# A change to a kernel

A Trainium2 kernel in raw Bass. Each change is traced through the code before it is run; then its result is given, and at the end why.

## The inputs

From the reference program:

~~~python
kernel_name = 'mk_adj_preln_d4_adj_r2_356be4'
~~~

The reference program's inputs, by name, type and shape:

~~~text
x: float32 [2048, 512]
adj: float32 [2048, 2048]
L0_gnn_W_seq: float32 [512, 512]
L0_gnn_a1: float32 [32]
L0_gnn_a2: float32 [32]
L0_gnn_W_out: float32 [512, 512]
L0_gnn_b_out: float32 [512]
L1_gnn_W: float32 [8, 512, 64]
L1_gnn_a1: float32 [8, 64]
L1_gnn_a2: float32 [8, 64]
L1_gnn_W1: float32 [256, 512]
L1_gnn_b1: float32 [256]
L1_gnn_W2: float32 [128, 256]
L1_gnn_b2: float32 [128]
L1_gnn_W3: float32 [256, 128]
L1_gnn_b3: float32 [256]
L1_gnn_W4: float32 [512, 256]
L1_gnn_b4: float32 [512]
L2_gnn_adj_scaling_factor: float32 []
L2_gnn_weight: float32 [512, 512]
L2_gnn_wgt_alpha: float32 []
L2_gnn_act_alpha: float32 []
L2_gnn_act_alpha2: float32 []
~~~

## The kernel

This version passes the check below. Parts that the changes do not touch are left out, as marked.

~~~python
from contextlib import ExitStack, contextmanager
import numpy as np
import concourse.bass as bass
from concourse import mybir
ALU = mybir.AluOpType
ACT = mybir.ActivationFunctionType
AXX = mybir.AxisListType.X
dt = mybir.dt
F32, F16, BF16, U8, I8, I32, FP8 = dt.float32, dt.float16, dt.bfloat16, dt.uint8, dt.int8, dt.int32, dt.float8e4
ds = bass.ds
P = 128
N, D = 2048, 512
NT = N // P
KT = D // P
CH = 4
NC = NT // CH
CW = CH * P
# ... lines 18 to 25 left out
def every(eng, start, end, step):
    with eng.Fori(start // step, end // step) as r:
# ... lines 28 to 52 left out
    def sb(name, shape, dtype):
        return ctx.enter_context(nc.sbuf_tensor(name, shape, dtype))
# ... lines 55 to 60 left out
def prepare(nc, k):
    with ExitStack() as ctx:
        sb, pb, sem = scope(nc, ctx)
        stage = [sb(f"stage{s}", [P, N], F32) for s in range(4)]
        a8 = [sb(f"a8_{s}", [P, N], U8) for s in range(2)]
        wl = [sb(f"wl{i}", [P, KT, D], F32) for i in range(2)]
        av = sb("av", [P, 4, D], F32)
        prod = [sb(f"prod{b}", [P, KT, D], F32) for b in range(2)]
# ... lines 69 to 74 left out
        turned, made, cnt, emp = sem("adj_turned"), sem("a8_made"), sem("edges_counted"), sem("empty_made")
# ... lines 76 to 80 left out
        def _(sp):
            def tiles(c):
                for s in range(CH):
                    sp.wait_ge(turned, 4 * c + (s - 3))
# ... lines 85 to 94 left out
            sp.dma_start(k.X[:], k.x.rearrange("(t p) n -> p t n", p=P)).then_inc(x_in, 16)
            for i, ap in enumerate((k.s_adj, k.s_wgt, k.s_act, k.s_act2)):
                sp.dma_start(k.scal[:, i:i + 1], ap.unsqueeze(0).to_broadcast([P, 1])).then_inc(sc_in, 16)
            with sp.Fori(2, NC) as c:
                tiles(c)
        @block.gpsimd
        def _(pool):
            pool.memset(k.ident[:], 0.0).then_inc(setup, 1)
# ... lines 103 to 106 left out
            for m in (k.ident, k.identb):
                pool.affine_select(out=m[:], in_=m[:], compare_op=ALU.not_equal, fill=1.0, base=0,
                                   pattern=[[-1, P]], channel_multiplier=1).then_inc(ready, 1)
            for c in range(NC):
# ... lines 111 to 113 left out
                for v in ((), (0,), (1,), (2, 3))[c]:
                    if v == 0:
                        pool.wait_ge(wl_in, 96)
                    if v >= 2:
                        pool.wait_ge(folded, KT * (v - 1))
                    pool.tensor_tensor(prod[v % 2][:], wl[v // 2][:], av[:, v, :].unsqueeze(1).to_broadcast([P, KT, D]),
# ... lines 120 to 124 left out
        def _(act):
            def tile(c, s, first):
                act.wait_ge(adj_in[s], 16 * c + 16)
                if not (first and s < 2):
                    act.wait_ge(a8_out[s % 2], 32 * c + 16 * (s // 2))
                act.activation(a8[s % 2][:], stage[s][:], ACT.Copy, scale=EDGE,
# ... lines 131 to 133 left out
            with act.Fori(1, NC) as c:
# ... lines 135 to 137 left out
        def _(pe):
            pe.wait_ge(ready, 4)
            with pe.Fori(0, NC) as c:
                for s in range(CH):
                    pe.wait_ge(adj_in[s], 16 * c + 16)
                    taken.free(pe, 4 * c + s)
                    for j in range(NT):
                        last = pe.transpose(adj_ps[:, (s % 2) * 4 + j // 4, (j % 4) * P:(j % 4 + 1) * P],
                                            stage[s][:, j * P:(j + 1) * P], k.ident[:])
                    last.then_inc(turned, 1)
            taken.over(pe, NT - 1)
            for q in range(NC):
                for j in range(NT):
                    last = pe.matmul(adj_ps[:, q, :], onesb[:], k.AT8[:, j, q * CW:(q + 1) * CW].bitcast(FP8),
# ... lines 152 to 154 left out
        def _(dve):
            taken.fill(dve)
            dve.memset(k.wab[:], 0.0).then_inc(cleared, 1)
            def fold(c):
# ... lines 159 to 163 left out
                for f in range(KT):
                    dve.tensor_reduce(k.wab[:, i, f, 32 * j:32 * j + H],
                                      prod[c % 2][:, f, :].rearrange("p (h d) -> p h d", h=H), AXX, ALU.add).then_inc(folded, 1)
            for c in range(NC):
                for s in range(CH):
                    dve.wait_ge(turned, 4 * c + s + 1)
                    dve.tensor_scalar(k.AT8[:, :, CW * c + P * s:CW * c + P * (s + 1)],
                                      adj_ps[:, (s % 2) * 4:(s % 2) * 4 + 4, :].rearrange("p b (j r) -> p (b j) r", r=P),
                                      EDGE, None, ALU.mult).then_inc(taken.sem, 1)
                    if c >= 2:
                        if c == 2 and s == 0:
                            dve.wait_ge(x_in, 16)
                        for t in range(2 * (CH * (c - 2) + s), 2 * (CH * (c - 2) + s) + 2):
                            dve.bn_stats(k.bn6[:, t, :], k.X[:, t, :]).then_inc(x_stat, 1)
# ... lines 178 to 180 left out
            fold(NC - 2)
            fold(NC - 1)
            for q in range(NC):
                dve.wait_ge(cnt, q + 1)
                dve.tensor_scalar(k.empty[:, q * CW:(q + 1) * CW], adj_ps[:, q, :], 0.0, EDGE, ALU.is_equal,
                                  ALU.mult).then_inc(emp, 1)
            dve.wait_ge(made, NT)
            dve.tensor_scalar(k.ecol[:, 0:NT], k.rowcnt[:], 0.0, None, ALU.is_equal).then_inc(emp, 1)
            dve.wait_ge(emp, NC + 1)
            dve.tensor_scalar(k.ecol[:, NT:2 * NT], k.ecol[:, 0:NT], -1.0, 1.0, ALU.mult, ALU.add)
# ... lines 191 to 194 left out
def ln_finish(k, act, dve, s_var, s_sd, did=None):
# ... lines 196 to 199 left out
    dve.tensor_scalar(k.rv[:], k.mv[:, :, 1], EPS, None, ALU.add).then_inc(s_var, 1)
# ... lines 201 to 204 left out
def newton(dve, did, r, v, tmp):
    did(dve.tensor_tensor(tmp, r, r, ALU.mult))
    did(dve.tensor_tensor(tmp, tmp, v, ALU.mult))
    did(dve.tensor_scalar(tmp, tmp, -0.5, 1.5, ALU.mult, ALU.add))
    did(dve.tensor_tensor(r, r, tmp, ALU.mult))
LN_STEPS = 6
def project(nc, k, i):
    H = k.heads[i]
    with ExitStack() as ctx:
        sb, pb, sem = scope(nc, ctx)
        w = sb(f"pw{i}", [P, KT, D], F32)
        h = [sb(f"ph{i}_{s}", [P, D], F32) for s in range(2)]
        hT = [sb(f"phT{i}_{s}", [P, KT, CW], F32) for s in range(2)]
        hs = sb(f"phs{i}", [P, NC, KT], F32)
        hb = sb(f"phb{i}", [P, KT, P], F32)
        psT = [pb(f"ppsT{i}_{s}", [P, KT, P]) for s in range(2)]
        psV = [pb(f"ppsV{i}_{s}", [P, D]) for s in range(2)]
        psR = [pb(f"ppsR{i}_{s}", [P, CW]) for s in range(2)]
# ... lines 223 to 225 left out
        t_done = sem(f"p_turned{i}")
# ... lines 227 to 235 left out
        else:
            wt = sb("wt", [P, KT, D], F32)
            sq = sb("wt_squares", [P, KT * D], F32)
            st = sb("wstat", [P, 8], F32)
# ... lines 240 to 245 left out
        def _(sp):
            sp.dma_start(w[:], k.w[i].rearrange("(k p) n -> p k n", p=P)).then_inc(w_in, 16)
            if i == 0:
# ... lines 249 to 251 left out
                with sp.Fori(0, NC - 1) as c:
                    for s in range(CH):
                        sp.wait_ge(s8_diag, 4 * c + (s + 1))
                        sp.dma_start(k.s8_dram[ds(CW * c + P * s, P), :], S8[s][:]).then_inc(s8_out[s], 16)
                    for s in range(CH):
                        sp.wait_ge(s8_out[s], 16 * c + 16)
                        sp.wait_ge(s8_deg, 4 * c + (s + 1))
                        sp.dma_start(S8[s][:], k.a8_dram[ds(CW * c + (CW + P * s), P), :]).then_inc(s8_in[s], 16)
                for s in range(CH):
                    sp.wait_ge(s8_diag, NT - CH + s + 1)
                    sp.dma_start(k.s8_dram[N - CW + P * s:N - CW + P * (s + 1), :], S8[s][:]).then_inc(s8_out[s], 16)
                for s in range(CH):
                    sp.wait_ge(s8_out[s], 16 * NC)
# ... lines 265 to 268 left out
        def _(act):
# ... lines 270 to 272 left out
            def norm_to(t, b):
                if not (isinstance(t, int) and t < 2):
                    act.wait_ge(t_done, t - 1)
                    passed(act, act_passed)
                act.activation(h[b][:], k.X[:, ds(t, 1), :].rearrange("p t n -> p (t n)"), ACT.Relu,
                               bias=k.nmr[:, ds(t, 1)], scale=k.rstd[:, ds(t, 1)]).then_inc(h_ready, 1)
            def values(t, b):
                act.wait_ge(v_ready, t + 1)
                act.activation(k.V[:, ds(t, 1), :].rearrange("p t n -> p (t n)"), psV[b][:], ACT.Copy).then_inc(v_taken.sem, 1)
            def degrees(t, s):
                act.wait_ge(s8_diag, t + 1)
                if not (isinstance(t, int) and t == 0):
                    act.wait_ge(deg_moved, t)
                passed(act, act_passed)
                act.activation(junk[:], S8[s][:].bitcast(FP8), ACT.Copy, accum_out=dsum[:]).then_inc(s8_deg, 1)
                act.wait_ge(s8_deg, t + 1)
                passed(act, act_passed)
                act.activation(k.deg[:, ds(t, 1)], dsum[:], ACT.Copy).then_inc(deg_moved, 1)
            def chunk(c):
                for s in range(CH):
                    t = CH * c + s
                    if not (isinstance(c, int) and c == NC - 1 and s >= 2):
                        norm_to(t + 2, s % 2)
                    if i == 0 and not (isinstance(c, int) and c == 0 and s == 0):
# ... lines 297 to 300 left out
            for c in range(NC):
                if i == 1 and c == 2:
                    act.wait_ge(wsteps, 2)
                    act.activation(sq[:], wflat, ACT.Square, accum_out=st[:, 2:3]).then_inc(wsq, 1)
                chunk(c)
            if i == 1:
                act.wait_ge(wsteps, 3)
                act.activation(st[:, 4:5], st[:, 3:4], ACT.Sqrt).then_inc(wroot, 1)
# ... lines 309 to 311 left out
        def _(dve):
# ... lines 313 to 315 left out
            if i == 0:
                dve.tensor_scalar(I4[:], k.ident[:], 4.0, None, ALU.mult, saturate=False).then_inc(i4, 1)
                dve.wait_ge(i4, 1)
            def symmetric(c, s):
# ... lines 320 to 323 left out
                dve.tensor_tensor(a, a, k.AT8[:, ds(t, 1), :].rearrange("p t n -> p (t n)").bitcast(FP8), ALU.add,
                                  saturate=False).then_inc(s8_sum, 1)
                dve.wait_ge(s8_sum, t + 1)
                dve.tensor_tensor(b, b, I4[:], ALU.add, saturate=False).then_inc(s8_diag, 1)
            def chunk(c, b):
                for s in range(CH):
                    t = 4 * c + s
                    dve.wait_ge(t_done, t + 1)
                    if s == 0 and c >= 2:
                        dve.wait_ge(r_ready, c - 1)
                    dve.tensor_copy(hT[b][:, :, s * P:(s + 1) * P], psT[s % 2][:]).then_inc(hT_taken.sem, 1)
                    if i == 0 and c + s:
                        symmetric(*divmod(CH * c + s - 1, CH))
                if i == 0 and c == NC - 1:
# ... lines 338 to 341 left out
                if i == 1:
                    hT_taken.over(dve, 4 * c + 3)
                    dve.tensor_reduce(hs[:, ds(c, 1), :].rearrange("p c k -> p (c k)"), hT[b][:], AXX, ALU.add).then_inc(s_ms, 1)
                dve.wait_ge(r_ready, c + 1)
                dve.tensor_copy(k.arow[0:H, ds(CW * c, CW)], psR[b][0:H, :])
                dve.tensor_copy(k.brow[0:H, ds(CW * c, CW)], psR[b][32:32 + H, :]).then_inc(r_taken.sem, 1)
            if i == 1:
                quantise = Chain(dve, wsteps)
                dve.wait_ge(w2_in, 16)
                dve.tensor_reduce(st[:, 0:1], wflat, AXX, ALU.add).then_inc(wsum, 1)
            for c in range(NC):
                chunk(c, c % 2)
                if i == 1 and c == 1:
                    dve.wait_ge(wtot, 1)
                    quantise(dve.tensor_scalar(st[:, 1:2], psW[:, 0:1], 1.0 / (D * D), None, ALU.mult))
                    quantise(dve.tensor_scalar(wflat, wflat, st[:, 1:2], None, ALU.subtract))
                if i == 1 and c == 3:
                    dve.wait_ge(wtot, 2)
                    quantise(dve.tensor_scalar(st[:, 3:4], psW[:, 1:2], 1.0 / (D * D - 1), None, ALU.mult))
            if i == 1:
                dve.wait_ge(s_ms, NC)
                dve.tensor_tensor(hs[:, 0:2, :], hs[:, 0:2, :], hs[:, 2:4, :], ALU.add).then_inc(s_ms, 1)
                dve.wait_ge(s_ms, NC + 1)
                dve.tensor_tensor(hs[:, 0, :], hs[:, 0, :], hs[:, 1, :], ALU.add).then_inc(s_ms, 1)
                dve.wait_ge(s_ms, NC + 2)
                for f in range(KT):
                    dve.tensor_scalar(hb[:, f, :], k.ones[:], hs[:, 0, f:f + 1], 1.0 / N, ALU.mult, ALU.mult).then_inc(s_ms, 1)
                dve.wait_ge(wroot, 1)
                quantise(dve.reciprocal(st[:, 5:6], st[:, 4:5]))
                quantise(dve.reciprocal(st[:, 6:7], k.scal[:, 1:2]))
                quantise(dve.tensor_scalar(wflat, wflat, st[:, 5:6], st[:, 6:7], ALU.mult, ALU.mult))
                quantise(dve.tensor_scalar(wflat, wflat, 1.0, -1.0, ALU.min, ALU.max))
                quantise(dve.tensor_scalar(wflat, wflat, 7.0, MAGIC, ALU.mult, ALU.add))
                quantise(dve.tensor_scalar(k.wq[:].rearrange("p k n -> p (k n)"), wflat, -MAGIC, None, ALU.add))
                dve.wait_ge(m_ready, 1)
                dve.tensor_copy(k.meanV[:], psV[0][:])
        @block.tensor
        def _(pe):
            pe.wait_ge(w_in, 16)
            def turn(c, s):
                t = 4 * c + s
                pe.wait_ge(h_ready, t + 1)
                hT_taken.free(pe, t)
                for f in range(KT):
                    last = pe.transpose(psT[s % 2][:, f, :], h[s % 2][:, f * P:(f + 1) * P], k.ident[:])
                last.then_inc(t_done, 1)
            def values(c, s, b):
# ... lines 389 to 391 left out
                for f in range(KT):
                    last = pe.matmul(psV[s % 2][:], hT[b][:, f, s * P:(s + 1) * P], w[:, f, :], start=(f == 0), stop=(f == KT - 1))
                last.then_inc(v_ready, 1)
            for c in range(NC):
                b = c % 2
                turn(c, 0)
                for s in range(CH):
                    if s + 1 < CH:
                        turn(c, s + 1)
                    values(c, s, b)
                r_taken.free(pe, c)
                for f in range(KT):
                    last = pe.matmul(psR[b][0:64, :], k.wab[:, i, f, :], hT[b][:, f, :], start=(f == 0), stop=(f == KT - 1))
                last.then_inc(r_ready, 1)
                if i == 1 and c in (0, 2):
                    pe.wait_ge(wsum if c == 0 else wsq, 1)
                    pe.matmul(psW[:, c // 2:c // 2 + 1], k.ones[:], st[:, c:c + 1], start=True, stop=True).then_inc(wtot, 1)
            if i == 1:
                v_taken.over(pe, NT - 1)
                pe.wait_ge(s_ms, NC + 2 + KT)
                for f in range(KT):
                    last = pe.matmul(psV[0][:], hb[:, f, :], w[:, f, :], start=(f == 0), stop=(f == KT - 1))
                last.then_inc(m_ready, 1)
def factors(nc, k, i):
    H = k.heads[i]
    with ExitStack() as ctx:
        sb, pb, sem = scope(nc, ctx)
# ... lines 419 to 426 left out
        s_d, s_e, s_z, s_t, s_o, s_b = (sem(f"f_{n}{i}") for n in ("dve", "exp", "zero", "turned", "out", "rows"))
# ... lines 428 to 437 left out
        def _(dve):
# ... lines 439 to 442 left out
            did(dve.tensor_scalar(t0[:], k.arow[0:H, :], mx[:, 0:1], 1.0 - SLOPE, ALU.add, ALU.mult))
# ... lines 444 to 455 left out
        def _(act):
            act.wait_ge(s_z, 1)
            act.wait_ge(s_d, 3)
            act.activation(f4[64:64 + H, :], k.brow[0:H, :], ACT.Exp, bias=mx[:, 1:2]).then_inc(s_e, 1)
            act.activation(f4[96:96 + H, :], k.brow[0:H, :], ACT.Exp, bias=mx[:, 2:3], scale=SLOPE).then_inc(s_e, 1)
            act.wait_ge(s_d, 6)
            act.activation(f4[0:H, :], t1[:], ACT.Exp).then_inc(s_e, 1)
            act.activation(f4[32:32 + H, :], t2[:], ACT.Exp).then_inc(s_e, 1)
        @block.tensor
        def _(pe):
            pe.wait_ge(s_b, 2)
            for t in range(NT):
                last = pe.transpose(ps2[:, t, :], f2[:, t * P:(t + 1) * P], k.ident[0:64, 0:64])
            last.then_inc(s_t, 1)
            pe.wait_ge(s_e, 4)
            for t in range(NT):
                last = pe.transpose(ps4[:, t, :], f4[:, t * P:(t + 1) * P], k.ident[:])
            last.then_inc(s_t, 1)
def attend(nc, k, i):
# ... lines 475 to 484 left out
    with ExitStack() as ctx:
        sb, pb, sem = scope(nc, ctx)
# ... lines 487 to 490 left out
        S = 3 if len(cg) < G else 2
# ... lines 492 to 507 left out
        def started(n, lag=0):
            return not isinstance(n, int) or n >= lag
        def running(n, lag=0):
            return not isinstance(n, int) or lag <= n < LAST + lag
# ... lines 512 to 529 left out
        def _(act):
            def hi(h, b):
# ... lines 532 to 534 left out
                act.activation(pair[b][:, :, 0:S:S - 1, 0, :], vf[:], ACT.Copy).then_inc(v_hi, 1)
            def take(n, m, g, u):
# ... lines 537 to 539 left out
                act.activation(raw[u][:, 2 * g:2 * g + 2].rearrange("p t s l w -> p t (s l w)"),
                               ps[:, 2 * g:2 * g + 2, 0:4 * W], ACT.Copy).then_inc(out_ps.sem, 1)
            def step(n, j, h, head):
                u = j % U
                for g in range(G):
                    if running(n):
# ... lines 546 to 550 left out
                        for jt in range(g * GT + on_dve[g], (g + 1) * GT):
                            last = act.activation(neg[u][:, jt, :].bitcast(I8), abc[u][:], ACT.Sign,
                                                  bias=k.bc[:, 0, jt, ds(head, 1)])
# ... lines 554 to 564 left out
        def _(dve):
# ... lines 566 to 572 left out
            def step(n, j, h, head):
# ... lines 574 to 609 left out
                if running(n, 2):
                    out_ps.over(dve, G * (n - 2) + G - 1)
                    r = raw[u][:].rearrange("p t s l w -> p (t s) l w")
                    dve.scalar_tensor_tensor(r[:, :, 0, :], r[:, :, 1, :], 1.0 / LO, r[:, :, 0, :], ALU.mult,
                                             ALU.add).then_inc(merged, 1)
# ... lines 615 to 622 left out
        def _(pool):
            def scale(h):
                if started(h, 1):
                    pool.wait_ge(v_lo, h)
                for s in range(2):
                    col = k.cc[:, s, :, ds(h, 1)]
                    pool.tensor_tensor(vf[:, :, s, 0:DH], k.V[:, :, ds(h * DH, DH)], col.to_broadcast([P, NT, DH]), ALU.mult)
# ... lines 630 to 634 left out
            def step(n, j, h, head):
                u = j % U
                v = 1 - u
                if running(n, 3):
# ... lines 639 to 646 left out
                    pool.tensor_tensor(tot[:], r[:, :, 0, 0, :], r[:, :, 1, 0, :], ALU.add).then_inc(summed, 1)
                if u == 1 and running(n) and h:
                    rest(head + 1, 1 - j // 2)
                for g in k.on_pool[i]:
                    if running(n):
# ... lines 652 to 654 left out
                        pool.tensor_tensor(pos[u][:].bitcast(I32)[:, q:q + GT],
                                           k.AT8[:].bitcast(I32)[:, sl, u * HW // 4:(u + 1) * HW // 4],
                                           neg[u][:].bitcast(I32)[:, sl], ALU.add).then_inc(pos_pool, 1)
                if running(n, 3):
                    pool.wait_ge(inverted, n - 2)
                    pool.tensor_tensor(k.V[:, v * IT:(v + 1) * IT, ds((head - 1 - v) * DH, DH)], tot[:, :, 0:DH],
# ... lines 661 to 709 left out
def finish0(nc, k):
    with ExitStack() as ctx:
        sb, pb, sem = scope(nc, ctx)
        w = sb("wout", [P, KT, D], F32)
        bias = sb("bout", [P, D], F32)
        o = [sb(f"o0_{s}", [P, D], F32) for s in range(2)]
        oT = [sb(f"o0T_{s}", [P, KT, P], F32) for s in range(2)]
        z = [sb(f"z0_{s}", [P, D], F32) for s in range(2)]
        e = [sb(f"e0_{s}", [P, D], F32) for s in range(2)]
        psT = [pb(f"o_psT{s}", [P, KT, P]) for s in range(2)]
        psO = [pb(f"o_psO{s}", [P, D]) for s in range(2)]
        w_in, x_in, x_out = sem("o_w_in"), sem("o_x_in"), sem("o_x_out")
        o_copied, t_done, p_done, z_made, m_made, x_made, st_made = (
            sem(f"o_{n}") for n in ("copied", "turned", "product", "z", "m", "x", "stats"))
# ... lines 724 to 727 left out
        def _(sp):
            sp.dma_start(w[:], k.w_out.rearrange("(k p) n -> p k n", p=P)).then_inc(w_in, 16)
            sp.dma_start(bias[:], k.b_out.unsqueeze(0).to_broadcast([P, D])).then_inc(w_in, 16)
            sp.dma_start(k.X[:], k.x.rearrange("(t p) n -> p t n", p=P)).then_inc(x_in, 16)
            with sp.Fori(0, NC) as c:
                sp.wait_ge(x_made, 4 * c + 4)
                sp.dma_start(k.x1_dram[ds(CW * c, CW), :].rearrange("(t p) n -> p t n", p=P),
                             k.X[:, ds(4 * c, 4), :]).then_inc(x_out, 16)
            sp.wait_ge(x_out, 16 * NC)
        @block.gpsimd
        def _(pool):
            def tile(c, s, first):
                t = 4 * c + s
                if not (first and s < 2):
                    pool.wait_ge(t_done, t - 1)
                pool.tensor_copy(o[s % 2][:], k.V[:, ds(t, 1), :].rearrange("p t n -> p (t n)")).then_inc(o_copied, 1)
            for s in range(CH):
                tile(0, s, True)
            with pool.Fori(1, NC) as c:
# ... lines 747 to 749 left out
        def _(pe):
            pe.wait_ge(w_in, 32)
            def turn(c, s):
                t = 4 * c + s
                pe.wait_ge(o_copied, t + 1)
                oT_taken.free(pe, t)
                for f in range(KT):
                    last = pe.transpose(psT[s % 2][:, f, :], o[s % 2][:, f * P:(f + 1) * P], k.ident[:])
                last.then_inc(t_done, 1)
            def product(c, s):
                t = 4 * c + s
                oT_taken.over(pe, t)
                z_free(pe, c, s)
                for f in range(KT):
                    last = pe.matmul(psO[s % 2][:], oT[s % 2][:, f, :], w[:, f, :], start=(f == 0), stop=(f == KT - 1))
                last.then_inc(p_done, 1)
            def z_free(pe, c, s):
                if not (isinstance(c, int) and s < 2):
                    pe.wait_ge(z_made, 4 * c + (s - 1))
            def chunk(c):
                turn(c, 0)
                for s in range(CH):
                    if s + 1 < CH:
                        turn(c, s + 1)
                    product(c, s)
            chunk(0)
            with pe.Fori(1, NC) as c:
                chunk(c)
        @block.scalar
        def _(act):
            oT_taken.fill(act)
            e_taken.fill(act)
            def expo(c, s):
                t = 4 * c + s
                act.wait_ge(m_made, t + 1)
                act.activation(e[s % 2][:], e[s % 2][:], ACT.Exp).then_inc(e_taken.sem, 1)
            def chunk(c, first):
                for s in range(CH):
                    t = 4 * c + s
                    act.wait_ge(t_done, t + 1)
                    if not (first and s < 2):
                        act.wait_ge(p_done, t - 1)
                    act.activation(oT[s % 2][:], psT[s % 2][:], ACT.Copy).then_inc(oT_taken.sem, 1)
                    if s:
                        expo(c, s - 1)
                expo(c, CH - 1)
            chunk(0, True)
            with act.Fori(1, NC) as c:
                chunk(c, False)
        @block.vector
        def _(dve):
            dve.wait_ge(w_in, 32)
            dve.wait_ge(x_in, 16)
            def tile(c, s, first):
                t = 4 * c + s
                x = k.X[:, ds(t, 1), :].rearrange("p t n -> p (t n)")
                dve.wait_ge(p_done, t + 1)
                dve.tensor_tensor(z[s % 2][:], psO[s % 2][:], bias[:], ALU.add).then_inc(z_made, 1)
                dve.wait_ge(z_made, t + 1)
                dve.tensor_scalar(e[s % 2][:], z[s % 2][:], 0.0, None, ALU.min).then_inc(m_made, 1)
                e_taken.over(dve, t)
                dve.scalar_tensor_tensor(z[s % 2][:], z[s % 2][:], 0.0, e[s % 2][:], ALU.max, ALU.add).then_inc(r_made, 1)
                dve.wait_ge(r_made, t + 1)
                dve.scalar_tensor_tensor(x, z[s % 2][:], -1.0, x, ALU.add, ALU.add).then_inc(x_made, 1)
                dve.wait_ge(x_made, t + 1)
                dve.bn_stats(k.bn6[:, ds(t, 1), :].rearrange("p t n -> p (t n)"), x).then_inc(st_made, 1)
            for s in range(CH):
                tile(0, s, True)
            with dve.Fori(1, NC) as c:
                for s in range(CH):
                    tile(c, s, False)
            aggregate(dve, k, st_made)
def aggregate(dve, k, st_made):
    dve.wait_ge(st_made, NT)
    for t in range(NT):
        dve.bn_aggr(k.mv[:, t, :], k.bn6[:, t, :])
def finish1(nc, k):
    with ExitStack() as ctx:
        sb, pb, sem = scope(nc, ctx)
        w1 = sb("w1", [P, 4, 256], F32)
        w2 = sb("w2", [P, 2, P], F32)
        w3 = sb("w3", [P, 256], F32)
        w4 = sb("w4", [P, 2, D], F32)
        b1, b2, b3 = sb("b1", [P, 2], F32), sb("b2", [P, 1], F32), sb("b3", [P, 2], F32)
        b4 = sb("b4", [P, D], F32)
# ... lines 835 to 841 stand in the diff
        z = sb("m_z", [P, D], F32)
        psT = [pb(f"m_psT{s}", [P, KT, P]) for s in range(2)]
        psM = [pb(f"m_psM{s}", [P, CW]) for s in range(2)]
        psO = [pb(f"m_psO{s}", [P, D]) for s in range(CH)]
        w_in, x_in, st_made, x_made = sem("m_w_in"), sem("m_x_in"), sem("m_stats"), sem("m_x")
        steps, e_made, en_made, t_done = sem("m_steps"), sem("m_exp"), sem("m_enc"), sem("m_turned")
        layer, relu, p_done, z_made = sem("m_layer"), sem("m_relu"), sem("m_product"), sem("m_z")
# ... lines 849 to 855 stand in the diff
                             (w3[:], k.m_w3), (w4[:], k.m_w4.rearrange("(k p) n -> p k n", p=P)), (b1[:], k.m_b1),
                             (b2[:], k.m_b2), (b3[:], k.m_b3), (b4[:], k.m_b4.unsqueeze(0).to_broadcast([P, D]))):
                sp.dma_start(dst, src).then_inc(w_in, 16)
            sp.dma_start(k.X[:], k.x1_dram[:].rearrange("(t p) n -> p t n", p=P)).then_inc(x_in, 16)
            sp.dma_start(k.AT8[:], k.at8_dram).then_inc(at8_in, 16)
            sp.wait_ge(at8_in, 16)
        @block.vector
# ... lines 863 to 962 stand in the diff
        h = [sb(f"q_h{s}", [P, D], F32) for s in range(2)]
        xq = [sb(f"q_x{s}", [P, D], BF16) for s in range(2)]
        qT = [sb(f"q_T{s}", [P, KT, P], BF16) for s in range(2)]
        y = [sb(f"q_y{s}", [P, D], F32) for s in range(2)]
        psT = [pb(f"q_psT{s}", [P, KT, 2 * P], BF16) for s in range(2)]
        psS = [pb(f"q_psS{s}", [P, D]) for s in range(2)]
        s_var, s_sd, s_ln, s_sc = sem("q_var"), sem("q_sd"), sem("q_ln"), sem("q_scalars")
        h_ready, h_steps, x_ready, t_done, s_done, y_steps, y_first = (
            sem(f"q_{n}") for n in ("h", "h_steps", "x", "turned", "support", "y_steps", "y_first"))
        qT_made = sem("q_T_made")
        block = ctx.enter_context(nc.Block())
        @block.vector
        def _(dve):
            ln_finish(k, None, dve, s_var, s_sd, Chain(dve, s_ln))
            did = Chain(dve, s_sc)
            sc = k.scal
            did(dve.reciprocal(sc[:, 8:12], sc[:, 0:4]))
            did(dve.tensor_scalar(sc[:, 4:5], sc[:, 2:3], 1.0 / 15, None, ALU.mult))
            did(dve.tensor_scalar(sc[:, 5:6], sc[:, 1:2], 1.0 / 7, None, ALU.mult))
            did(dve.tensor_scalar(sc[:, 6:7], sc[:, 3:4], 1.0 / 15, None, ALU.mult))
            def quant(c, s, first):
                t = 4 * c + s
                a = h[s % 2][:]
                did = Chain(dve, h_steps, 2 * t)
                dve.wait_ge(h_ready, t + 1)
                did(dve.tensor_scalar(a, a, sc[:, 10:11], 1.0, ALU.mult, ALU.min))
                did(dve.tensor_scalar(a, a, 15.0, MAGIC, ALU.mult, ALU.add))
                if not (first and s < 2):
                    dve.wait_ge(t_done, t - 1)
                dve.tensor_scalar(xq[s % 2][:], a, -MAGIC, None, ALU.add).then_inc(x_ready, 1)
            def supp(c, s):
                t = 4 * c + s
                a = y[s % 2][:]
                did = Chain(dve, y_steps, 2 * t)
                dve.wait_ge(s_done, t + 1)
                dve.tensor_scalar(a, psS[s % 2][:], sc[:, 4:5], sc[:, 5:6], ALU.mult, ALU.mult).then_inc(y_first, 1)
                dve.wait_ge(y_first, t + 1)
                did(dve.tensor_scalar(a, a, 0.0, sc[:, 11:12], ALU.max, ALU.mult))
                did(dve.tensor_scalar(a, a, 1.0, 15.0, ALU.min, ALU.mult))
                dve.tensor_scalar(k.Q[:, ds(t, 1), :].rearrange("p t n -> p (t n)"), a, MAGIC, -MAGIC, ALU.add, ALU.add)
            def chunk(c, first):
                quant(c, 0, first)
                for s in range(CH):
                    if s + 1 < CH:
                        quant(c, s + 1, first)
                    supp(c, s)
            chunk(0, True)
            with dve.Fori(1, NC) as c:
                chunk(c, False)
        @block.scalar
        def _(act):
            ln_finish(k, act, None, s_var, s_sd)
            act.wait_ge(s_ln, LN_STEPS)
            def norm(c, s, first):
                t = 4 * c + s
                if not (first and s < 2):
                    act.wait_ge(x_ready, t - 1)
                act.activation(h[s % 2][:], k.X[:, ds(t, 1), :].rearrange("p t n -> p (t n)"), ACT.Relu,
                               bias=k.nmr[:, ds(t, 1)], scale=k.rstd[:, ds(t, 1)]).then_inc(h_ready, 1)
            def take(c, s, first):
                t = 4 * c + s
                act.wait_ge(t_done, t + 1)
                if not (first and s < 2):
                    act.wait_ge(s_done, t - 1)
                act.activation(qT[s % 2][:], psT[s % 2][:, :, 0:P], ACT.Copy).then_inc(qT_made, 1)
            def chunk(c, first):
                norm(c, 0, first)
                for s in range(CH):
                    if s + 1 < CH:
                        norm(c, s + 1, first)
                    take(c, s, first)
            chunk(0, True)
            with act.Fori(1, NC) as c:
                chunk(c, False)
        @block.tensor
        def _(pe):
            def tile(c, s, first):
                t = 4 * c + s
                pe.wait_ge(x_ready, t + 1)
                if not (first and s < 2):
                    pe.wait_ge(qT_made, t - 1)
                for f in range(KT):
                    last = pe.transpose(psT[s % 2][:, f, 0:P], xq[s % 2][:, f * P:(f + 1) * P], k.identb[:])
                last.then_inc(t_done, 1)
                pe.wait_ge(qT_made, t + 1)
                if not (first and s < 2):
                    pe.wait_ge(y_first, t - 1)
                for f in range(KT):
                    last = pe.matmul(psS[s % 2][:], qT[s % 2][:, f, :], k.wq[:, f, :], start=(f == 0), stop=(f == KT - 1))
# ... lines 1052 to 1054 left out
            with pe.Fori(1, NC) as c:
# ... lines 1056 to 1059 left out
def propagate(nc, k):
    with ExitStack() as ctx:
        sb, pb, sem = scope(nc, ctx)
        S8 = sb("S8", [P, NT, N], U8)
        Z = k.V[:].bitcast(F16).rearrange("p t (m n) -> p t m n", m=2)
# ... lines 1065 to 1072 left out
        deg_steps, c_made, p_done, stats, ln, sd_made, z_made, z_hi, z_lo, taken = (sem(f"l_{n}") for n in names)
# ... lines 1074 to 1077 left out
        def _(sp):
            for q in range(4):
                sp.dma_start(S8[:, 4 * q:4 * q + 4, :], k.s8_dram[q * CW:(q + 1) * CW, :].rearrange("(t p) n -> p t n", p=P)).then_inc(a_in[q], 16)
            with sp.Fori(0, NT) as t:
                sp.wait_ge(taken, 2 * NT + t + 1)
                sp.dma_start(k.out[ds(P * t, P), :], k.X[:, ds(t, 1), :].rearrange("p t n -> p (t n)")).then_inc(s_out, 16)
# ... lines 1084 to 1087 left out
        def _(pool):
            def columns(r, t, s, src, first):
                if not (first and s < 2):
# ... lines 1091 to 1130 left out
        def _(act):
            act.wait_ge(deg_steps, 2)
            act.activation(dt_[:], dinv[:], ACT.Sqrt).then_inc(root, 1)
            for c in range(NC):
# ... lines 1135 to 1138 left out
                for s in range(CH):
# ... lines 1140 to 1142 left out
                    act.activation(zf[s][:], k.X[:, t, :], ACT.Relu, bias=k.nmr[:, t:t + 1], scale=k.rstd[:, t:t + 1]).then_inc(z_made, 1)
                    act.activation(Z[:, t, 0, :], k.X[:, t, :], ACT.Relu, bias=k.nmr[:, t:t + 1], scale=k.rstd[:, t:t + 1]).then_inc(z_hi, 1)
            with every(act, 0, NT, 2) as t:
                for s in range(2):
                    act.wait_ge(taken, NT + t + (s + 1))
                    act.activation(Y[:, ds(t + s, 1), 0, :].rearrange("p t n -> p (t n)"), zf[s][:], ACT.Copy).then_inc(z_hi, 1)
        @block.vector
        def _(dve):
# ... lines 1151 to 1163 left out
            def residual(t):
                dve.wait_ge(p_done, t + 1)
                dve.scalar_tensor_tensor(k.X[:, t, :], ps[:, t % 8, :], k.scal[:, 7:8], k.X[:, t, :], ALU.mult, ALU.add).then_inc(taken, 1)
                dve.wait_ge(taken, t + 1)
                dve.bn_stats(k.bn6[:, t, :], k.X[:, t, :]).then_inc(stats, 1)
            def norm(c):
                did = Chain(dve, ln, LNS * c)
                cs = slice(CH * c, CH * c + CH)
                rs, nm = k.rstd[:, cs], k.nmr[:, cs]
                dve.wait_ge(stats, CH * c + CH)
                for t in range(CH * c, CH * c + CH):
                    last = dve.bn_aggr(k.mv[:, t, :], k.bn6[:, t, :])
                last.then_inc(stats_in, 1)
                dve.wait_ge(stats_in, c + 1)
                did(dve.tensor_scalar(k.rv[:, cs], k.mv[:, cs, 1], EPS, None, ALU.add))
                dve.wait_ge(sd_made, c + 1)
                did(dve.reciprocal(rs, k.sd[:, cs]))
                newton(dve, did, rs, k.rv[:, cs], k.sd[:, cs])
                did(dve.tensor_tensor(rs, rs, dm[:, cs], ALU.mult))
                did(dve.scalar_tensor_tensor(nm, k.mv[:, cs, 0], -1.0, rs, ALU.mult, ALU.mult))
            def low(c):
                for t in range(CH * c, CH * c + CH):
                    dve.wait_ge(z_made, t + 1)
                    dve.wait_ge(z_hi, t + 1)
                    dve.tensor_tensor(Z[:, t, 1, :], zf[t % CH][:], Z[:, t, 0, :], ALU.subtract).then_inc(z_lo, 1)
            for c in range(NC):
# ... lines 1190 to 1194 left out
            low(NC - 1)
# ... lines 1196 to 1202 left out
            with every(dve, 0, NT, 2) as t:
                for s in range(2):
                    x = flat(k.X, t + s)
                    dve.wait_ge(p_done, 2 * NT + t + (s + 1))
                    dve.scalar_tensor_tensor(x, ps[:, 4 * s, :], 0.5 / YS, x, ALU.mult, ALU.add).then_inc(taken, 1)
# ... lines 1208 to 1211 left out
def program(nc, args, out):
# ... lines 1213 to 1232 left out
    with ExitStack() as ctx:
        sb, pb, sem = scope(nc, ctx)
        k.ident, k.ones = sb("ident", [P, P], F32), sb("ones", [P, P], F32)
# ... lines 1236 to 1238 left out
        k.ecol = sb("ecol", [P, 2 * NT], F32)
        k.rowcnt = sb("rowcnt", [P, NT], F32)
        k.deg = sb("deg", [P, NT], F32)
        k.wq = sb("wq", [P, KT, D], BF16)
        k.wab = sb("wab", [P, 2, KT, 64], F32)
        k.scal = sb("scal", [P, 12], F32)
        k.bn6 = sb("bn6", [P, NT, 6], F32)
        k.mv = sb("mv", [P, NT, 2], F32)
        k.rv, k.sd, k.rstd, k.nmr = (sb(n, [P, NT], F32) for n in ("rv", "sd", "rstd", "nmr"))
        k.meanV = sb("meanV", [P, D], F32)
# ... lines 1249 to 1251 left out
        k.V = sb("V", [P, NT, D], F32)
        for i in range(2):
            with ExitStack() as rows:
                sr = scope(nc, rows)[0]
                k.X = sr(f"X_{i}", [P, NT, D], F32)
# ... lines 1257 to 1265 left out
        k.X = sb("X_2", [P, NT, D], F32)
# ... lines 1267 to 1295 left out
~~~

## The check

Each version is built for the chip and then run in the instruction-level simulator with its race detector on. The run must end, and the outputs must be finite and agree with the reference within bounds. A version can fail by a data race, a semaphore race, a deadlock, NaN or inf, wrong values, a read of memory that it has not written, or a refusal by the build. The simulator fills memory that was never written with NaN and refuses most reads of bytes that still belong to an earlier tile. The race detector takes semaphore waits and drains, with what follows from them, as order. Queue order serves between TensorE's matmuls and transposes, except in the row-tile case below; on another engine it does not order a compute instruction's write after an earlier compute instruction's read, whatever the distance. It also counts as data races, when nothing orders them, two engines on one PSUM bank and 32-partition quadrant, reads included; two matmuls from different row tiles of one tiling mode into one bank and quadrant; and two Pool instructions in which different Q7 cores both read or both write the same 16 partitions, the cores being counted from each operand's start partition. A wait on an engine's compute instruction covers its earlier compute instructions. Most reads of SBUF or PSUM bytes last written under another tensor's name are refused, padding included.

## Change 1, to the kernel above

~~~diff
--- before.py
+++ after.py
@@ -835,7 +835,7 @@
         st = [sb(f"m_st{s}", [P, D], F32) for s in range(2)]
         e = [sb(f"m_e{s}", [P, D], F32) for s in range(2)]
         en = [sb(f"m_en{s}", [P, D], F32) for s in range(2)]
-        eT = sb("m_eT", [P, KT, CW], F32)
+        eT = [sb(f"m_eT{b}", [P, KT, CW], F32) for b in range(2)]
         o1 = sb("m_o1", [P, 2, CW], F32)
         o2 = sb("m_o2", [P, CW], F32)
         o3 = sb("m_o3", [P, 2, CW], F32)
@@ -849,7 +849,7 @@
         eT_made, at8_in = sem("m_eT_made"), sem("m_at8_in")
         block = ctx.enter_context(nc.Block())
         RELUS = 5
-        STEPS = 4
+        STEPS = 3
         @block.sync
         def _(sp):
             for dst, src in ((w1[:], k.m_w1.rearrange("(k p) n -> p k n", p=P)), (w2[:], k.m_w2.rearrange("(k p) n -> p k n", p=P)),
@@ -863,100 +863,109 @@
         def _(dve):
             dve.wait_ge(w_in, 128)
             dve.wait_ge(x_in, 16)
-            def enc(c, s, first):
-                t = 4 * c + s
+            def exponent(t):
                 did = Chain(dve, steps, STEPS * t)
-                a, q = st[s % 2][:], e[s % 2][:]
-                o = k.V[:, ds(t, 1), :].rearrange("p t n -> p (t n)")
-                did(dve.tensor_scalar(a, o, k.ecol[:, ds(NT + t, 1)], None, ALU.mult))
-                did(dve.scalar_tensor_tensor(a, k.meanV[:], k.ecol[:, ds(t, 1)], a, ALU.mult, ALU.add))
+                a, q = st[t % 2][:], e[t % 2][:]
+                if t >= 2:
+                    dve.wait_ge(en_made, t - 1)
+                did(dve.tensor_scalar(a, k.V[:, t, :], k.ecol[:, NT + t:NT + t + 1], None, ALU.mult))
+                did(dve.scalar_tensor_tensor(a, k.meanV[:], k.ecol[:, t:t + 1], a, ALU.mult, ALU.add))
                 did(dve.tensor_scalar(q, a, 0.0, None, ALU.min))
-                did(dve.tensor_scalar(a, a, 0.0, None, ALU.max))
+            def encode(t):
                 dve.wait_ge(e_made, t + 1)
-                if not (first and s < 2):
+                if t >= 2:
                     dve.wait_ge(t_done, t - 1)
-                dve.scalar_tensor_tensor(en[s % 2][:], q, -1.0, a, ALU.add, ALU.add).then_inc(en_made, 1)
-                dve.wait_ge(t_done, t + 1)
-                if s == 0 and not first:
-                    dve.wait_ge(relu, RELUS * c - 3)
-                dve.tensor_copy(eT[:, :, s * P:(s + 1) * P], psT[s % 2][:]).then_inc(eT_made, 1)
-            def out(c, s):
-                t = 4 * c + s
-                x = k.X[:, ds(t, 1), :].rearrange("p t n -> p (t n)")
+                dve.scalar_tensor_tensor(en[t % 2][:], st[t % 2][:], 0.0, e[t % 2][:], ALU.max, ALU.add).then_inc(en_made, 1)
+            def out(t):
+                x = k.X[:, t, :]
                 dve.wait_ge(p_done, t + 1)
-                dve.tensor_tensor(z[:], psO[s][:], b4[:], ALU.add).then_inc(z_made, 1)
+                dve.tensor_tensor(z[:], psO[t % CH][:], b4[:], ALU.add).then_inc(z_made, 1)
                 dve.wait_ge(z_made, t + 1)
                 dve.tensor_tensor(x, x, z[:], ALU.add).then_inc(x_made, 1)
                 dve.wait_ge(x_made, t + 1)
-                dve.bn_stats(k.bn6[:, ds(t, 1), :].rearrange("p t n -> p (t n)"), x).then_inc(st_made, 1)
-            for s in range(CH):
-                enc(0, s, True)
-            with dve.Fori(1, NC) as c:
-                for s in range(CH):
-                    enc(c, s, False)
-                for s in range(CH):
-                    out(c - 1, s)
-            for s in range(CH):
-                out(NC - 1, s)
+                dve.bn_stats(k.bn6[:, t, :], x).then_inc(st_made, 1)
+            for c in range(NC + 2):
+                for s in range(CH + 1):
+                    t = CH * c + s
+                    if c < NC and s < CH:
+                        exponent(t)
+                    if c < NC and s:
+                        encode(t - 1)
+                    if c >= 2 and s:
+                        out(t - 1 - 2 * CH)
             aggregate(dve, k, st_made)
         @block.scalar
         def _(act):
-            def expo(c, s):
-                act.wait_ge(steps, STEPS * (4 * c + s) + 3)
-                act.activation(e[s % 2][:], e[s % 2][:], ACT.Exp).then_inc(e_made, 1)
-            def relus(c):
-                for r, (dst, bias) in enumerate(((o1[:, 0, :], b1[:, 0:1]), (o1[:, 1, :], b1[:, 1:2]), (o2[:], b2[:]),
-                                                 (o3[:, 0, :], b3[:, 0:1]), (o3[:, 1, :], b3[:, 1:2]))):
+            def expo(t):
+                act.wait_ge(steps, STEPS * (t + 1))
+                act.activation(e[t % 2][:], e[t % 2][:], ACT.Exp).then_inc(e_made, 1)
+            def turned(t):
+                s = t % CH
+                act.wait_ge(t_done, t + 1)
+                act.activation(eT[t // CH % 2][:, :, s * P:(s + 1) * P], psT[s % 2][:], ACT.Copy, bias=-1.0).then_inc(eT_made, 1)
+            def relus(c, rs):
+                for r in rs:
+                    dst, bias = ((o1[:, 0, :], b1[:, 0:1]), (o1[:, 1, :], b1[:, 1:2]), (o2[:], b2[:]),
+                                 (o3[:, 0, :], b3[:, 0:1]), (o3[:, 1, :], b3[:, 1:2]))[r]
                     act.wait_ge(layer, RELUS * c + r + 1)
                     act.activation(dst, psM[(r + 1) % 2][:] if r > 1 else psM[r][:], ACT.Relu, bias=bias).then_inc(relu, 1)
             act.wait_ge(w_in, 128)
-            for s in range(CH):
-                expo(0, s)
-            with act.Fori(1, NC) as c:
-                relus(c - 1)
-                for s in range(CH):
-                    expo(c, s)
-            relus(NC - 1)
+            for c in range(-1, NC):
+                t = CH * (c + 1)
+                following = c + 1 < NC
+                if following:
+                    expo(t)
+                    expo(t + 1)
+                for rs, s in (((0, 1), 0), ((2,), 1), ((3, 4), 2)):
+                    if c >= 0:
+                        relus(c, rs)
+                    if following:
+                        turned(t + s)
+                        if s < 2:
+                            expo(t + s + 2)
+                if following:
+                    turned(t + 3)
         @block.tensor
         def _(pe):
             pe.wait_ge(w_in, 128)
-            def turns(c):
-                for s in range(CH):
-                    t = 4 * c + s
-                    pe.wait_ge(en_made, t + 1)
-                    if s >= 2 or not isinstance(c, int):
-                        pe.wait_ge(eT_made, t - 1)
-                    for f in range(KT):
-                        last = pe.transpose(psT[s % 2][:, f, :], en[s % 2][:, f * P:(f + 1) * P], k.ident[:])
-                    last.then_inc(t_done, 1)
-            def mlp(c):
-                pe.wait_ge(eT_made, 4 * c + 4)
+            def turn(t):
+                if t >= NT:
+                    return
+                pe.wait_ge(en_made, t + 1)
+                if t >= 2:
+                    pe.wait_ge(eT_made, t - 1)
+                for f in range(KT):
+                    last = pe.transpose(psT[t % 2][:, f, :], en[t % 2][:, f * P:(f + 1) * P], k.ident[:])
+                last.then_inc(t_done, 1)
+            for t in range(CH):
+                turn(t)
+            for c in range(NC):
+                pe.wait_ge(eT_made, CH * c + CH)
+                if c:
+                    pe.wait_ge(relu, RELUS * c)
                 for r in range(2):
-                    if not (isinstance(c, int) and c == 0):
-                        pe.wait_ge(relu, RELUS * c)
                     for f in range(4):
-                        last = pe.matmul(psM[r][:], w1[:, f, r * P:(r + 1) * P], eT[:, f, :], start=(f == 0), stop=(f == 3))
+                        last = pe.matmul(psM[r][:], w1[:, f, r * P:(r + 1) * P], eT[c % 2][:, f, :], start=(f == 0), stop=(f == 3))
                     last.then_inc(layer, 1)
+                turn(CH * c + CH)
                 pe.wait_ge(relu, RELUS * c + 2)
                 for f in range(2):
                     last = pe.matmul(psM[1][:], w2[:, f, :], o1[:, f, :], start=(f == 0), stop=(f == 1))
                 last.then_inc(layer, 1)
+                turn(CH * c + CH + 1)
                 pe.wait_ge(relu, RELUS * c + 3)
                 for r in range(2):
                     pe.matmul(psM[r][:], w3[:, r * P:(r + 1) * P], o2[:], start=True, stop=True).then_inc(layer, 1)
+                turn(CH * c + CH + 2)
                 pe.wait_ge(relu, RELUS * c + 5)
                 for s in range(CH):
-                    t = 4 * c + s
-                    if not (isinstance(c, int) and c == 0):
+                    t = CH * c + s
+                    if c:
                         pe.wait_ge(z_made, t - 3)
                     for f in range(2):
                         last = pe.matmul(psO[s][:], o3[:, f, s * P:(s + 1) * P], w4[:, f, :], start=(f == 0), stop=(f == 1))
                     last.then_inc(p_done, 1)
-            turns(0)
-            mlp(0)
-            with pe.Fori(1, NC) as c:
-                turns(c)
-                mlp(c)
+                turn(CH * c + CH + 3)
 def support(nc, k):
     with ExitStack() as ctx:
         sb, pb, sem = scope(nc, ctx)
~~~

### Trace

1. Hunks, all in `finish1`.
- `eT` becomes two SBUF buffers, chosen per chunk.
- `STEPS` goes from 4 to 3, the stride of `steps`.
- DVE: `enc` splits into `exponent` and `encode`; the max and the -1 leave their places; the `psT` copy leaves; `out` lags two chunks; loops unroll. Touches `st`, `e`, `en`, `z`, `psO`, `steps`, `en_made`, `e_made`, `t_done`.
- ACT: new `turned` copies `psT` into `eT` with `bias=-1.0` and raises `eT_made`; `relus` splits into groups (0,1), (2), (3,4).
- PE: `turn(t)` is placed between the MLP layers; touches `psT`, `psM`, `psO`.

2. Orders as written.
- DVE, chunk c<4: exponent(4c), then exponent(t), encode(t-1) and, from c=2, out(t-9) for s=1..3; s=4 gives encode(4c+3) and out(4c-5). c=2 yields out 0..3, c=5 yields out 12..15. `st_made` reaches 16.
- ACT, c=-1: expo0, expo1, turned0, expo2, turned1, expo3, turned2, turned3. c=0: expo4, expo5, relu0, relu1, turned4, expo6, relu2, turned5, expo7, relu3, relu4, turned6, turned7. c=3: relus only.
- PE: turn0..3; per c: layer 1, turn(4c+4), layer 2, turn(4c+5), layer 3, turn(4c+6), outputs, turn(4c+7).

3. `steps`. The body of `Chain` is left out. `exponent` makes three `did` calls from base `STEPS * t`, so the min of tile t brings `steps` to 3t+3, and `expo` waits `STEPS * (t + 1)`. Tile 15 gives 48 on both sides. `support` uses the same shape, base `2 * t` with two calls.

4. `st`, `e`, `en`. Can exponent(t) overwrite slot t%2 while encode(t-2) reads it? `dve.wait_ge(en_made, t - 1)` is met only by encode(t-2), which stands earlier on DVE (exponent2 follows encode0, exponent4 follows encode3). That encode waited `e_made` t-1, so expo(t-2) is covered too. encode(t) waits `e_made` t+1, which follows `steps` 3t+3, so it sees both `st` and `e`. Its write of `en[t % 2]` waits `t_done` t-1, the end of turn(t-2). All three pairs are ordered by semaphores.

5. Values. Old: exp(min(a,0)) - 1 + max(a,0). New: `en` = max(st,0) + e, and -1 is added in `turned`. A constant added to every element commutes with the transpose. Only fp32 rounding differs.

6. Is `ACT.Copy` with `bias=-1.0` legal? ScalarE reads PSUM and writes SBUF, all F32. The Trainium skill, "ScalarE: Activation LUTs", gives every ACTIVATE as func(scale·in + bias) with scale and bias as immediates or per-partition operands, and places copy in every table set. The operand is an immediate of that kind, the output is a strided [P,4,128] view matching `psT`. By that description Copy yields in - 1.

7. `psT`. turn(t) waits `eT_made` t-1, raised by turned(t-2), the last reader of slot t%2. turned(t) waits `t_done` t+1 and reads `psT[s % 2]`, equal to t%2 since CH is 4. Each slot is 4·128·4 = 2048 bytes, one bank. While ACT reads slot t%2, PE can only write the other slot. DVE no longer reads `psT`, so two readers never meet there.

8. `eT`. The old `dve.wait_ge(relu, RELUS * c - 3)` is removed. Does turned for chunk c+1 overwrite `eT[(c+1)%2]` while layer 1 of chunk c-1 reads it? For turned8 (c=1), `act.wait_ge(t_done, 9)` is met by turn8, which follows both earlier layer-1 groups on PE, and a wait on an engine's compute instruction covers its earlier compute instructions. ACT also waited `layer` 7 just before. Layer 1 of chunk c waits `eT_made` 4c+4, so all four column blocks are written under that name first: `eT[0]` by turned0..3, `eT[1]` by turned4..7.

9. `psM`. Readers: r=0→psM[0], r=1→psM[1], r=2→psM[1], r=3→psM[0], r=4→psM[1].
- Layer 1 waits `relu` 5c, all reads of the previous chunk.
- Layer 2 writes psM[1] after `relu` 5c+2.
- Layer 3 writes psM[0] then psM[1] after `relu` 5c+3; relu3 reads psM[0] at `layer` 5c+4 while PE writes psM[1], another bank.
- relu0 reads psM[0] while PE fills psM[1], likewise apart.

10. `o1`, `o2`, `o3`. relu0 of chunk c+1 waits `layer` 5c+6, a PE instruction after layers 2, 3 and the output matmuls of chunk c. Every overwrite therefore follows the reads of the old contents.

11. `psO` and `z`. Output s of chunk c≥1 waits `z_made` t-3, raised by out(t-4), the previous reader of `psO[s]`. out(t) waits `p_done` t+1. For `z`: out(t+1) writes it after `dve.wait_ge(x_made, t + 1)`. In the new neighbours, `bn_stats` reads `x` and writes `bn6`, which exponent and encode leave alone.

12. Deadlock, first trips. exponent0, exponent1 run; expo0 frees encode0; turn0, turned0 follow; exponent2 needs `en_made` 1, held. expo2 needs `steps` 9, and exponent2 precedes encode1. encode2 needs expo2 (after turned0) and turn0. encode3 needs expo3, after turned1, after turn1, after encode1. turn2, turn3 need `eT_made` 1, 2. Chunk 0 completes.

13. PE c=0. expo4, expo5 need exponent4, exponent5, both ahead of encode4. Layer 1 needs `eT_made` 4, so relu0, relu1 run. turn4 needs encode4: `e_made` 5, `t_done` 3. turned4, expo6, then relu2 after layer 2. turn5 needs encode5 (expo5 done, `t_done` 4). turned5, expo7 (exponent7 needs `en_made` 6), relu3, relu4. turn6 needs encode6 (`e_made` 7, `t_done` 5) and `eT_made` 5. Outputs, then turn7 needs encode7 (`t_done` 6) and turned5. `p_done` reaches 4.

14. Does the lagging `out` block PE? DVE c=2: exponent8, exponent9, encode8, out0, exponent10, encode9, out1, exponent11, encode10, out2, encode11, out3. The outs need `p_done` ≤ 4, already given. PE c=1 outputs come after turn10 and need `z_made` 1..4. out3 stands behind encode11, which needs expo11 and `t_done` 10 (turn9). expo11 follows turned9 on ACT, ahead of relu3, and needs exponent11, which follows out1. Nothing there needs turn11 or the chunk-1 outputs, so `z_made` reaches 4. c=2 repeats this with all indices raised by 4.

15. Last trips. PE c=3: all turns return at `t >= NT`; layer 1 needs `eT_made` 16 from turned15, after turn15 at the end of PE c=2. Outputs 12..15 need `z_made` 9..12 from DVE c=4, which needs `p_done` 12. DVE c=5 then needs `p_done` 16. The run ends with `relu` 20, `layer` 20.

16. Semaphores. Each of `steps`, `e_made`, `en_made`, `eT_made`, `t_done`, `relu`, `layer` has a single raising engine in fixed order; `eT_made` moved wholly to ACT. Every threshold names one instruction.

17. Space. `eT` grows by 8192 bytes per partition. `finish1` holds w1 4096, w2 1024, w3 1024, w4 4096, b4 2048, st/e/en 12288, eT 16384, o1..o3 10240, z 2048, small biases 20: about 52 KiB. X, V and AT8 add 96 KiB, wq, meanV, wab and identities about 10 KiB. Some global allocations are left out. `prepare` holds stage 32, a8 4, wl 16, av 8, prod 16 = 76 KiB beside X and AT8, more than `finish1` now takes. PSUM stays at 8 banks.

18. Forecast. No race, cycle or unwritten read was found. The riskiest new access is the write of `eT[t // CH % 2]` in `turned`, which lost its `relu` wait and is closed by `act.wait_ge(t_done, t + 1)`. The remaining exposure is the build's handling of an immediate bias on Copy. The version should pass.

Verdict before the run: it passes the check (chance of passing: 80 in 100).

### Result

The version passed the check.

## Why change 1 passed

A near version failed with a data race:

~~~text
RaceCondition: Single-core race (core 0)
WRITE(m_st0) without proper synchronization with prior op READ(m_st0) which is DVE instruction #1045, but this WRITE is only synchronized with DVE instructions through #1044.
Prior Instruction I-7736 : DVE TensorScalarPtr wait:S[m_exp]>=1 out=[dt.float32@m_en0_set:[[512, 128], [1, 512]]] in=[dt.float32@m_st0_set:[[512, 128], [1, 512]], 0, dt.float32@m_e0_set:[[512, 128], [1, 512]]] op0=AluOpType.max reverse0=False op1=AluOpType.add reverse1=False apply_transpose=False is_tensor_scalar_addr=False is_scalar_tensor_tensor=True is_tensor_tensor_scan=False negate_second_output=False  update:S[m_enc]++1
[cut]
~~~

From that version to this one:

~~~diff
--- before.py
+++ after.py
@@ -867,4 +867,6 @@
                 did = Chain(dve, steps, STEPS * t)
                 a, q = st[t % 2][:], e[t % 2][:]
+                if t >= 2:
+                    dve.wait_ge(en_made, t - 1)
                 did(dve.tensor_scalar(a, k.V[:, t, :], k.ecol[:, NT + t:NT + t + 1], None, ALU.mult))
                 did(dve.scalar_tensor_tensor(a, k.meanV[:], k.ecol[:, t:t + 1], a, ALU.mult, ALU.add))
~~~

The tightest place is the reuse of `st[t % 2]` on DVE. The old `enc` followed each encode with `dve.wait_ge(t_done, t + 1)`, and that turn had waited on `en_made`, so the reads of `st` and `e` were closed before the slot came round again. The change moves the `psT` copy to ACT, and that wait leaves DVE with it. DVE now runs exponent0, exponent1, encode0, exponent2, so the write `did(dve.tensor_scalar(a, k.V[:, t, :], ...))` for t=2 stands directly behind encode0, which reads `st[0]`.

The rule comes from the check: on an engine other than TensorE, queue order does not order a compute instruction's write after an earlier compute instruction's read. The line that keeps it right is `dve.wait_ge(en_made, t - 1)`. For t=2 it asks for 1, raised only by encode0 on completion; for t=15 it asks for 14, from encode13.

The near version lacks those two lines, and its message matches. The prior instruction I-7736 waits `m_exp`>=1, reads `m_st0` and `m_e0`, writes `m_en0` and raises `m_enc`: that is encode0, DVE #1045. The write to `m_st0` was synchronized only through #1044, which the order makes the min of exponent1; the message is cut before it prints the write, and the first write to `m_st0` behind encode0 is the first instruction of exponent2. Whether a chip would corrupt data there is not run, and the Trainium skill, "VectorE: DVE Perf Modes", measures stale reads after a write between consecutive DVE instructions, not this write after a read.

The trace in hindsight. Step 4 decided it: it named `dve.wait_ge(en_made, t - 1)` as the guard on `st`. Step 18 ranked the `eT` write as riskiest; the near run points to `st`.

In step 4, exponent4 does follow encode3; the encode it waits for is encode2 (`en_made` 3), earlier still. In step 8, `layer` 7 is the right value for turned8, the case it names.

Step 3 rested on the left-out `Chain` body, step 17 on left-out allocations. The result settles that the build accepts `bias=-1.0` on Copy, that space fits and that simulated values agree; chip behaviour is not run.

To carry over. When a change moves a consumer to another engine and unrolls the rest into a new order, list the waits that left with it, and for each double-buffered slot check that a semaphore wait or a drain, or what follows from one, puts the next write on the same non-TensorE engine after the slot's last reader.
